# Partition-major row layout for the layer tables with remapped tail gather indices, part of the lane one-hots moved to the scalar engine, and the tail schedule counted in real tiles

A Trainium2 kernel in raw Bass, reviewed for correctness before it was run.

## The reference

~~~python
import numpy as np
import jax
import jax.numpy as jnp
def _softmax(x, axis=-1):
    return jax.nn.softmax(x, axis=axis)
def _gelu(x):
    return jax.nn.gelu(x, approximate=True)
def _silu(x):
    return jax.nn.silu(x)
def _sigmoid(x):
    return jax.nn.sigmoid(x)
def _layernorm(x, axis=-1, eps=1e-05):
    m = jnp.mean(x, axis=axis, keepdims=True)
    v = jnp.var(x, axis=axis, keepdims=True)
    return (x - m) / jnp.sqrt(v + eps)
def _scatter_add(tgt, idx, src, axis=0):
    return tgt.at[idx].add(src)
def _segment_sum(src, seg, n):
    return jax.ops.segment_sum(src, seg, n)
kernel_name = 'mk_gnn_preln_d4_gnn_r8_d9ea29'
def setup_inputs(seed: int=0):
    np.random.seed(seed)
    _w = jnp.asarray
    def _rec_inputs():
        import jax
        import jax.numpy as jnp
        _gk = jax.random.key(seed)
        x = -0.0005121 + 1.001 * jax.random.normal(jax.random.fold_in(_gk, 1), (12500, 64), jnp.float32)
        src = jax.random.randint(jax.random.fold_in(_gk, 2), (200000,), 0, 12500, jnp.int32)
        dst = jax.random.randint(jax.random.fold_in(_gk, 3), (200000,), 0, 12500, jnp.int32)
        _o = jnp.argsort(dst, stable=True)
        src = src[_o]
        dst = dst[_o]
        edge_attr_8 = -4.12889e-05 + 1 * jax.random.normal(jax.random.fold_in(_gk, 12), (200000, 8), jnp.float32)
        return (x, src, dst, edge_attr_8)
    x, src, dst, edge_attr_8 = _rec_inputs()
    def _L0_gnn_setup():
        import jax, jax.numpy as jnp
        import numpy as np
        N_NODES = 6250
        N_EDGES = 100000
        D = 64
        N_BASIS = 8
        key = jax.random.key(seed)
        ks = jax.random.split(key, 16)
        inp = {'p': jax.random.normal(ks[0], (N_NODES, D), dtype=jnp.float32), 'idx_i': jax.random.randint(ks[1], (N_EDGES,), 0, N_NODES), 'idx_j': jax.random.randint(ks[2], (N_EDGES,), 0, N_NODES), 'basis': jax.random.normal(ks[3], (N_EDGES, N_BASIS), dtype=jnp.float32), 'pp_W1': jax.random.normal(ks[4], (D, D), dtype=jnp.float32) / np.sqrt(D), 'pp_b1': jnp.zeros((D,), dtype=jnp.float32), 'pp_W2': jax.random.normal(ks[5], (D, D), dtype=jnp.float32) / np.sqrt(D), 'pp_b2': jnp.zeros((D,), dtype=jnp.float32), 'pi_W1': jax.random.normal(ks[6], (2 * D, D), dtype=jnp.float32) / np.sqrt(2 * D), 'pi_b1': jnp.zeros((D,), dtype=jnp.float32), 'pi_W2': jax.random.normal(ks[7], (D, D), dtype=jnp.float32) / np.sqrt(D), 'pi_b2': jnp.zeros((D,), dtype=jnp.float32), 'pi_W3': jax.random.normal(ks[8], (D, D * N_BASIS), dtype=jnp.float32) / np.sqrt(D), 'ii_W1': jax.random.normal(ks[9], (D, D), dtype=jnp.float32) / np.sqrt(D), 'ii_b1': jnp.zeros((D,), dtype=jnp.float32), 'ii_W2': jax.random.normal(ks[10], (D, D), dtype=jnp.float32) / np.sqrt(D), 'ii_b2': jnp.zeros((D,), dtype=jnp.float32)}
        return inp
    _L0_gnn_all = _L0_gnn_setup()
    _L0_gnn_in = {k: v for k, v in _L0_gnn_all.items() if k in ('pp_W1', 'pp_b1', 'pp_W2', 'pp_b2', 'pi_W1', 'pi_b1', 'pi_W2', 'pi_b2', 'pi_W3', 'ii_W1', 'ii_b1', 'ii_W2', 'ii_b2')}
    del _L0_gnn_all
    def _L1_gnn_setup():
        import jax, jax.numpy as jnp
        import numpy as np
        N = 12500
        D = 64
        E = 125000
        def _gcn_layer(x, src, dst, W):
            n = x.shape[0]
            deg = jax.ops.segment_sum(jnp.ones_like(dst, dtype=x.dtype), dst, num_segments=n)
            deg_inv_sqrt = jax.lax.rsqrt(deg + 1.0)
            h = x * deg_inv_sqrt[:, None]
            agg = jax.ops.segment_sum(h[src], dst, num_segments=n)
            agg = (agg + x) * deg_inv_sqrt[:, None]
            return jax.nn.relu(agg @ W.T)
        key = jax.random.key(seed)
        k1, k2, k3, k4, k5 = jax.random.split(key, 5)
        x = jax.random.normal(k1, (N, D), dtype=jnp.float32)
        edge_index = jax.random.randint(k2, (2, E), 0, N, dtype=jnp.int64)
        def xavier(k, shape):
            limit = float(np.sqrt(6.0 / (shape[0] + shape[1])))
            return jax.random.uniform(k, shape, dtype=jnp.float32, minval=-limit, maxval=limit)
        W1 = xavier(k3, (D, D))
        W2 = xavier(k4, (D, D))
        W3 = xavier(k5, (D, D))
        return {'x': x, 'edge_index': edge_index, 'W1': W1, 'W2': W2, 'W3': W3}
    _L1_gnn_all = _L1_gnn_setup()
    _L1_gnn_in = {k: v for k, v in _L1_gnn_all.items() if k in ('W1', 'W2', 'W3')}
    del _L1_gnn_all
    def _L2_gnn_setup():
        import jax, jax.numpy as jnp
        import numpy as np
        NUM_NODES = 12500
        EMB_DIM = 64
        NUM_LAYERS = 3
        NUM_EDGES = 200000
        key = jax.random.key(seed)
        k_edge, k_emb = jax.random.split(key)
        edge_index = jax.random.randint(k_edge, (2, NUM_EDGES), 0, NUM_NODES, dtype=jnp.int32)
        emb = jax.random.normal(k_emb, (NUM_NODES, EMB_DIM), dtype=jnp.float32) * 0.01
        return {'edge_index': edge_index, 'emb': emb}
    _L2_gnn_all = _L2_gnn_setup()
    _L2_gnn_in = {k: v for k, v in _L2_gnn_all.items() if k in ()}
    del _L2_gnn_all
    def _L3_gnn_setup():
        import jax, jax.numpy as jnp
        import numpy as np
        N_NODES = 12500
        N_EDGES = 200000
        D_IN = 64
        D_OUT = 64
        key = jax.random.key(seed)
        k_x, k_e, k_w1, k_b1, k_w2, k_b2 = jax.random.split(key, 6)
        x = jax.random.normal(k_x, (N_NODES, D_IN), dtype=jnp.float32)
        edge_index = jax.random.randint(k_e, (2, N_EDGES), 0, N_NODES, dtype=jnp.int64)
        s1 = 1.0 / np.sqrt(D_IN)
        s2 = 1.0 / np.sqrt(D_OUT)
        W1 = jax.random.uniform(k_w1, (D_OUT, D_IN), minval=-s1, maxval=s1, dtype=jnp.float32)
        b1 = jax.random.uniform(k_b1, (D_OUT,), minval=-s1, maxval=s1, dtype=jnp.float32)
        W2 = jax.random.uniform(k_w2, (D_OUT, D_OUT), minval=-s2, maxval=s2, dtype=jnp.float32)
        b2 = jax.random.uniform(k_b2, (D_OUT,), minval=-s2, maxval=s2, dtype=jnp.float32)
        eps = jnp.float32(0.0)
        return {'x': x, 'edge_index': edge_index, 'eps': eps, 'W1': W1, 'b1': b1, 'W2': W2, 'b2': b2}
    _L3_gnn_all = _L3_gnn_setup()
    _L3_gnn_in = {k: v for k, v in _L3_gnn_all.items() if k in ('eps', 'W1', 'b1', 'W2', 'b2')}
    del _L3_gnn_all
    return {'x': x, 'src': src, 'dst': dst, 'edge_attr_8': edge_attr_8, 'L0_gnn_pp_W1': _L0_gnn_in['pp_W1'], 'L0_gnn_pp_b1': _L0_gnn_in['pp_b1'], 'L0_gnn_pp_W2': _L0_gnn_in['pp_W2'], 'L0_gnn_pp_b2': _L0_gnn_in['pp_b2'], 'L0_gnn_pi_W1': _L0_gnn_in['pi_W1'], 'L0_gnn_pi_b1': _L0_gnn_in['pi_b1'], 'L0_gnn_pi_W2': _L0_gnn_in['pi_W2'], 'L0_gnn_pi_b2': _L0_gnn_in['pi_b2'], 'L0_gnn_pi_W3': _L0_gnn_in['pi_W3'], 'L0_gnn_ii_W1': _L0_gnn_in['ii_W1'], 'L0_gnn_ii_b1': _L0_gnn_in['ii_b1'], 'L0_gnn_ii_W2': _L0_gnn_in['ii_W2'], 'L0_gnn_ii_b2': _L0_gnn_in['ii_b2'], 'L1_gnn_W1': _L1_gnn_in['W1'], 'L1_gnn_W2': _L1_gnn_in['W2'], 'L1_gnn_W3': _L1_gnn_in['W3'], 'L3_gnn_eps': _L3_gnn_in['eps'], 'L3_gnn_W1': _L3_gnn_in['W1'], 'L3_gnn_b1': _L3_gnn_in['b1'], 'L3_gnn_W2': _L3_gnn_in['W2'], 'L3_gnn_b2': _L3_gnn_in['b2']}
def reference(x, src, dst, edge_attr_8, L0_gnn_pp_W1, L0_gnn_pp_b1, L0_gnn_pp_W2, L0_gnn_pp_b2, L0_gnn_pi_W1, L0_gnn_pi_b1, L0_gnn_pi_W2, L0_gnn_pi_b2, L0_gnn_pi_W3, L0_gnn_ii_W1, L0_gnn_ii_b1, L0_gnn_ii_W2, L0_gnn_ii_b2, L1_gnn_W1, L1_gnn_W2, L1_gnn_W3, L3_gnn_eps, L3_gnn_W1, L3_gnn_b1, L3_gnn_W2, L3_gnn_b2):
    import jax
    import jax.numpy as jnp
    def _L0_gnn_ref(p, idx_i, idx_j, basis, pp_W1, pp_b1, pp_W2, pp_b2, pi_W1, pi_b1, pi_W2, pi_b2, pi_W3, ii_W1, ii_b1, ii_W2, ii_b2):
        import jax, jax.numpy as jnp
        import numpy as np
        N_NODES = 6250
        N_EDGES = 100000
        D = 64
        N_BASIS = 8
        p1 = jnp.tanh(p @ pp_W1 + pp_b1) @ pp_W2 + pp_b2
        inter = jnp.concatenate([p1[idx_i], p1[idx_j]], axis=-1)
        inter = inter @ pi_W1 + pi_b1
        inter = inter @ pi_W2 + pi_b2
        inter = inter @ pi_W3
        inter = inter.reshape(inter.shape[0], D, N_BASIS)
        i1 = jnp.einsum('ecb,eb->ec', inter, basis)
        i1 = jnp.tanh(i1 @ ii_W1 + ii_b1) @ ii_W2 + ii_b2
        out = jax.ops.segment_sum(i1, idx_j, num_segments=p1.shape[0])
        return out
    def _L1_gnn_ref(x, edge_index, W1, W2, W3):
        import jax, jax.numpy as jnp
        import numpy as np
        N = 12500
        D = 64
        E = 125000
        def _gcn_layer(x, src, dst, W):
            n = x.shape[0]
            deg = jax.ops.segment_sum(jnp.ones_like(dst, dtype=x.dtype), dst, num_segments=n)
            deg_inv_sqrt = jax.lax.rsqrt(deg + 1.0)
            h = x * deg_inv_sqrt[:, None]
            agg = jax.ops.segment_sum(h[src], dst, num_segments=n)
            agg = (agg + x) * deg_inv_sqrt[:, None]
            return jax.nn.relu(agg @ W.T)
        src, dst = (edge_index[0], edge_index[1])
        h = _gcn_layer(x, src, dst, W1)
        h = _gcn_layer(h, src, dst, W2)
        h = _gcn_layer(h, src, dst, W3)
        return h
    def _L2_gnn_ref(edge_index, emb):
        import jax, jax.numpy as jnp
        import numpy as np
        NUM_NODES = 12500
        EMB_DIM = 64
        NUM_LAYERS = 3
        NUM_EDGES = 200000
        src, dst = (edge_index[0], edge_index[1])
        n = emb.shape[0]
        deg = jax.ops.segment_sum(jnp.ones_like(src, dtype=emb.dtype), dst, num_segments=n)
        dinv = jnp.where(deg > 0, jax.lax.rsqrt(jnp.maximum(deg, 1.0)), 0.0)
        norm = dinv[src] * dinv[dst]
        x = emb
        out = emb
        for _ in range(NUM_LAYERS):
            msgs = norm[:, None] * x[src]
            x = jax.ops.segment_sum(msgs, dst, num_segments=n)
            out = out + x
        return out / (NUM_LAYERS + 1)
    def _L3_gnn_ref(x, edge_index, eps, W1, b1, W2, b2):
        import jax, jax.numpy as jnp
        import numpy as np
        N_NODES = 12500
        N_EDGES = 200000
        D_IN = 64
        D_OUT = 64
        src = edge_index[0]
        dst = edge_index[1]
        agg = jax.ops.segment_sum(x[src], dst, num_segments=x.shape[0])
        h = (1.0 + eps) * x + agg
        h = jax.nn.relu(h @ W1.T + b1)
        h = h @ W2.T + b2
        return h
    edge_index = jnp.stack([src, dst])
    h = jnp.maximum(_layernorm(x, axis=-1), 0.0)
    x = x + _L0_gnn_ref(h, src, dst, edge_attr_8, L0_gnn_pp_W1, L0_gnn_pp_b1, L0_gnn_pp_W2, L0_gnn_pp_b2, L0_gnn_pi_W1, L0_gnn_pi_b1, L0_gnn_pi_W2, L0_gnn_pi_b2, L0_gnn_pi_W3, L0_gnn_ii_W1, L0_gnn_ii_b1, L0_gnn_ii_W2, L0_gnn_ii_b2)
    h = jnp.maximum(_layernorm(x, axis=-1), 0.0)
    x = x + _L1_gnn_ref(h, edge_index, L1_gnn_W1, L1_gnn_W2, L1_gnn_W3)
    h = jnp.maximum(_layernorm(x, axis=-1), 0.0)
    x = x + _L2_gnn_ref(edge_index, h)
    h = jnp.maximum(_layernorm(x, axis=-1), 0.0)
    x = x + _L3_gnn_ref(h, edge_index, L3_gnn_eps, L3_gnn_W1, L3_gnn_b1, L3_gnn_W2, L3_gnn_b2)
    return x
_drawn_inputs = setup_inputs
def setup_inputs(seed=0):
    import zlib
    import numpy as np
    out = dict(_drawn_inputs(seed))
    spreads = {'L0_gnn_pp_b1': (0.0, 0.1),
     'L0_gnn_pp_b2': (0.0, 0.1),
     'L0_gnn_pi_b1': (0.0, 0.1),
     'L0_gnn_pi_b2': (0.0, 0.1),
     'L0_gnn_ii_b1': (0.0, 0.1),
     'L0_gnn_ii_b2': (0.0, 0.1)}
    factors = {'L3_gnn_b1': 8.0, 'L3_gnn_b2': 3.185}
    for name, (base, spread) in spreads.items():
        noise = np.random.default_rng([zlib.crc32(name.encode()), seed]).standard_normal(out[name].shape)
        drawn = base * np.exp(spread * noise) if base else spread * noise
        out[name] = jnp.asarray(drawn.astype(out[name].dtype))
    for name, factor in factors.items():
        out[name] = (out[name] * factor).astype(out[name].dtype)
    return out
~~~

## The kernel before

This version passed the check below.

Parts that the change does not touch are left out, as marked.

~~~python
import numpy as np
import concourse.bass as bass
from concourse import mybir
from contextlib import ExitStack
F32 = mybir.dt.float32
F16 = mybir.dt.float16
F8 = mybir.dt.float8e4
U16 = mybir.dt.uint16
I32 = mybir.dt.int32
U8 = mybir.dt.uint8
ALU = mybir.AluOpType
ACT = mybir.ActivationFunctionType
AX = mybir.AxisListType
P = 128
D = 64
NB = 8
N_NODES = 12500
N_EDGES = 200000
TILES = -(-N_NODES // P)
NP = TILES * P
TAIL = N_NODES - (TILES - 1) * P
GROUPS = 7
GT = TILES // GROUPS
GC = GT * P
BANKS = 4
BC = GC // BANKS
LO = 2048.0
UC = 64
UNITS = NP // UC
BU = BC // UC
A_BYTES = UNITS * P * TILES * UC
PAIRS = TILES // 2
PARTS = [(0, 34), (34, 66), (66, 98)]
CHUNKS = len(PARTS) * BANKS
SLOTS = 3
XT = 7
BD = 5
UB = -(-UC // BD)
UP = -(-UB // 2)
CELLS = PAIRS * BD
CW = CELLS + CELLS % 2
ODD = 256.0
CODE = 2.0 ** -9
BLOCKS = UNITS * UB
BQ = -(-BLOCKS // P)
FAR = 1 << 14
W = P
ET = 8
EG = ET * P
STEPS = 98
EGROUPS = 2 * STEPS
ETILES = EGROUPS * ET
EP = ETILES * P
HG = EG // 2
HT = ET // 2
HW = W // 2
HALVES = 2 * EGROUPS
PLACED, AHEAD = 8, 4
RING = 2048
BCOLS = (EP + 2 * EG) * NB // P
BPIECE = BCOLS // 4
SEQ = EP + 3 * EG
SPAN = -(-N_EDGES // P)
DEGREE = 48
REACH = 4
KW = SPAN + DEGREE - 1 + REACH
ROWS = -(-N_EDGES // P) + 1
assert EGROUPS == UNITS and CHUNKS % SLOTS == 0 and BPIECE * 4 * P == (EP + 2 * EG) * NB and SEQ % P == 0
LAYERS = 7
FULL = 5
MIXED_BANKS = 2
DENSE_UNITS = (BANKS * FULL + MIXED_BANKS) * BU
TAIL_FROM = DENSE_UNITS * UC
TAIL_FIRST = 153
TAIL_GROUPS = EGROUPS - TAIL_FIRST
TAIL_BASE = 9600
TAIL_COLS = NP + W - TAIL_BASE
TAIL_RING = 4
HALF_NEEDS = {11: 17, 12: 31, 13: TAIL_GROUPS}
NODE_LAG = 5
NODE_TILES = (EGROUPS - 1 - NODE_LAG) // 2 + 1
COUNTS_A_PAIR = DENSE_UNITS * UP // STEPS
# ... lines 83 to 113 left out
def build(nc, w, out):
    x = w["x"]
    A = nc.dram_tensor("counts", (A_BYTES // 2,), U16, kind="Internal").ap()
    Us = nc.dram_tensor("u_source", (NP, 4 * D), F16, kind="Internal").ap()
    Ud = nc.dram_tensor("u_target", (NP + W, 4 * D), F16, kind="Internal").ap()
    B16 = nc.dram_tensor("basis_halves", (2 * NB, EP + 2 * EG), F16, kind="Internal").ap()
    ring_of = nc.dram_tensor("targets_in_ring", (SEQ,), F16, kind="Internal").ap()
    messages = nc.dram_tensor("messages", (EP, D + 1), F32, kind="Internal").ap()
    rows16 = nc.dram_tensor("feature_rows", (NP, D), F32, kind="Internal").ap()
    tables = [nc.dram_tensor(f"layer_rows{q}", (NP, 2 * D), F16, kind="Internal").ap() for q in range(2)]
    irregular = nc.dram_tensor("irregular", (1, 1), I32, kind="Internal").ap()
    G = {"messages": messages, "rows": rows16, "tables": tables, "irregular": irregular, "src": w["srcT"], "dst": w["dstT"]}
    A_units = A.rearrange("(u p k c) -> u p k c", u=UNITS, p=P, k=PAIRS)
    with ExitStack() as ctx:
        sb = lambda n, s, d: ctx.enter_context(nc.sbuf_tensor(n, s, d))
        T = {}
# ... lines 130 to 140 left out
        with ExitStack() as edge:
            esb = lambda n, s, d: edge.enter_context(nc.sbuf_tensor(n, s, d))
# ... lines 143 to 157 left out
        G["signals"] = {n: ctx.enter_context(nc.semaphore("d_" + n)) for n in LAYER_SIGNALS}
        dense(nc, T, A_units, w, out, G)
        dense_general(nc, T, w, out, G)
def prepare(nc, T, x, w, Us, Ud, B16, ring_of, irregular):
    with ExitStack() as c:
        sb = lambda n, s, d: c.enter_context(nc.sbuf_tensor(n, s, d))
        ps = lambda n, s: c.enter_context(nc.psum_tensor(n, s, F32))
        sem = lambda n: c.enter_context(nc.semaphore(n))
# ... lines 166 to 216 left out
        S = {n: sem("p_" + n) for n in (
# ... lines 218 to 285 left out
        def _(act):
# ... lines 287 to 310 left out
            with act.Fori(0, GROUPS) as g:
                act.wait_ge(S["var"], g + 1)
                nc.scalar.activation(small[:, 2, :], small[:, 2, :], ACT.Sqrt, bias=T["eps"][:, :]).then_inc(S["root"], 1)
                for b in range(4):
                    act.wait_ge(S["tp"], 4 * g + b + 1)
                    nc.scalar.copy(hT[:, 512 * b:512 * b + cols[b]], psA[0:D, b, 0:cols[b]]).then_inc(S["tp_ev"], 1)
                for b in range(4):
                    act.wait_ge(S["z1"], 4 * g + b + 1)
                    nc.scalar.activation(t1T[0:D, BC * b:BC * b + BC], psB[0:D, b, 0:BC], ACT.Tanh, bias=ppb1[:, :]).then_inc(S["z1_ev"], 1)
                act.wait_ge(S["st"], 32 * g)
                for b in range(4):
# ... lines 322 to 328 left out
            for i in range(2 * BQ // 4):
                act.wait_ge(S["turned"], i + 1)
                to = T["cell"] if i < BQ // 4 else T["lane"]
                j = i % (BQ // 4)
                nc.scalar.copy(to[:, 512 * j:512 * j + 512], (psA, psB)[i // 4 % 2][:, i % 4, :]).then_inc(S["turned_ev"], 1)
        @blk.vector
        def _(dve):
# ... lines 336 to 375 left out
            nc.vector.memset(pairs_seen[:, :], 0.0)
            ch(nc.vector.tensor_scalar(found[:, :], found[:, :], -1.0, 0.0, ALU.add, ALU.max))
            nc.vector.tensor_scalar(row_of[:, :], found[:, :], float(ROWS - 1), None, ALU.min).then_inc(S["chunk_at"], 1)
            lines = [P, BQ, P]
            ends = rec[:, :, :].rearrange("p q (e h) -> p q e h", h=2)
            start_of = first[:, :].unsqueeze(2).to_broadcast(lines)
            def find_places():
                base = samples[:, :].rearrange("p (g t) -> p g t", t=ET)[:, :, 0]
                half_base = samples[:, :].rearrange("p (g t) -> p g t", t=HT)[:, :, 0]
                ch(nc.vector.tensor_scalar(low_p[:, :], iota_p[:, :], HW - 0.5, float(HW), ALU.is_gt, ALU.mult))
                ch(nc.vector.tensor_tensor(low_p[:, :], iota_p[:, :], low_p[:, :], ALU.subtract))
                ch(nc.vector.tensor_scalar(node_i[:, :], half_base, low_p[:, :], None, ALU.add))
                ch(nc.vector.tensor_scalar(node_i[:, :], node_i[:, :], RING - 1, None, ALU.bitwise_and))
                ch(nc.vector.tensor_copy(T["nodeid"][:, :], node_i[:, :]))
                ch(nc.vector.tensor_tensor(T["dloc"][:, :].rearrange("p (g t) -> p g t", t=ET), dT[:, :].rearrange("p (g t) -> p g t", t=ET),
                                           base.unsqueeze(2).to_broadcast([P, EGROUPS, ET]), ALU.subtract))
                ch(nc.vector.tensor_copy(T["tail_dloc"][:, :], T["dloc"][:, TAIL_FIRST * ET:ETILES]))
                ch(nc.vector.tensor_scalar(faults[:, 6:7], base[:, TAIL_FIRST:TAIL_FIRST + 1], float(TAIL_BASE), None, ALU.is_lt))
                ch(nc.vector.tensor_scalar(faults[:, 7:8], base[:, TAIL_FIRST:TAIL_FIRST + 1], TAIL_FROM - 0.5, None, ALU.is_gt))
# ... lines 395 to 406 left out
            def find_records():
# ... lines 408 to 411 left out
                ch(nc.vector.tensor_reduce(out=found[:, :], in_=near[:, :, :], op=ALU.add, axis=AX.X))
                nc.vector.scalar_tensor_tensor(out=at[:, :], in0=row_of[:, :], scalar=float(P), in1=found[:, :], op0=ALU.mult, op1=ALU.add).then_inc(S["rec_at"], 1)
            def keys_in_order():
                dve.wait_ge(S["keys"], 32)
# ... lines 416 to 463 left out
            ch(nc.vector.tensor_scalar(part[:, :, :], ends[:, :, :, 0], P, None, ALU.bitwise_and))
            nc.vector.scalar_tensor_tensor(out=far[:, :, :], in0=part[:, :, :], scalar=ODD / P, in1=far[:, :, :], op0=ALU.mult, op1=ALU.add).then_inc(S["cell"], 1)
            dve.wait_ge(S["cell"], 1)
            ch(nc.vector.tensor_scalar(found[:, :], near[:, :, P - 1], BD - 0.5, None, ALU.is_lt))
            ch(nc.vector.tensor_scalar(part[:, :, :], ends[:, :, :, 0], P - 1, None, ALU.bitwise_and))
            nc.vector.tensor_copy(near[:, :, :], part[:, :, :]).then_inc(S["lane"], 1)
            ch(nc.vector.tensor_reduce(out=faults[:, 4:5], in_=found[:, :], op=ALU.max, axis=AX.X))
            nc.vector.tensor_reduce(out=faults[:, 11:12], in_=faults[:, 0:11], op=ALU.add, axis=AX.X).then_inc(S["faults"], 1)
# ... lines 472 to 478 left out
        def _(pe):
# ... lines 480 to 520 left out
            for i in range(2 * BQ // 4):
                pe.wait_ge(S["cell"] if i < BQ // 4 else S["lane"], 1)
                if i >= 8:
                    pe.wait_ge(S["turned_ev"], i - 7)
# ... lines 525 to 533 left out
def edges(nc, T, A_units, Us, Ud, B16, ring_of, w, G):
    dst_seq = w["dst_seq"]
    with ExitStack() as c:
        sb = lambda n, s, d: c.enter_context(nc.sbuf_tensor(n, s, d))
        ps = lambda n, s: c.enter_context(nc.psum_tensor(n, s, F32))
        sem = lambda n: c.enter_context(nc.semaphore(n))
# ... lines 540 to 547 left out
        to_node = two(sb, "to_node", [P, ET, HW], F32)
        gathered = two(sb, "gathered", [P, ET, 4 * D], F16)
        u = two(sb, "u", [P, HG], F32)
        msgT = two(sb, "msgT", [P, HG], F32)
        msg = two(sb, "msg", [P, ET, D + 1], F32)
        lane_hot = [sb(f"lane_hot{i}", [P, 2, P], F16) for i in range(PLACED)]
        cell_hot = [sb(f"cell_hot{i}", [P, 2, CW], F16) for i in range(PLACED)]
        unit = two(sb, "unit", [P, PAIRS, UC], U16)
        first_target = sb("first_target", [1, HALVES], I32)
        ps_b = ps("ps_b", [P, 4, HG])
        ps_u = ps("ps_u", [P, HG])
        ps_m = ps("ps_m", [P, HG])
        ps_c = ps("ps_c", [P, 512])
        ps_tw = ps("ps_tw", [P, 512])
        ps_x = ps_tw[:, 2 * P + 2 * HW:2 * P + 2 * HW + D + 1]
        ps_t, ps_w = ps_tw[:, 0:2 * P], [ps_tw[0:D + 1, 2 * P + HW * h:2 * P + HW * h + HW] for h in range(2)]
        aggT = T["aggT"]
        S = {n: sem("e_" + n) for n in ("init dst0 dst1 win0 win1 bas0 bas1 rows00 rows01 rows10 rows11 from u_done u_out b_done z_done m_done tanh t_done t_out to summed added "
                                        "placed counted emptied kept0 kept1 bases W2 nodes taken").split()}
        blk = c.enter_context(nc.Block())
        LAST = EGROUPS - 1
        def only_if_regular(eng, program):
            flag = eng.value_load(G["irregular"], min_val=0, max_val=1)
            with eng.If(flag < 1):
                program(eng)
        def counts_of(g):
            return range((COUNTS_A_PAIR * g + 1) // 2, (COUNTS_A_PAIR * (g + 1) + 1) // 2)
        def nodes_after(g):
            if g < EGROUPS:
                return [(g - NODE_LAG) // 2] if g >= NODE_LAG and (g - NODE_LAG) % 2 == 0 else []
            return [NODE_TILES + g - EGROUPS] if NODE_TILES + g - EGROUPS < TILES else []
        def nodes_before(g):
            return sum(len(nodes_after(i)) for i in range(g))
        def blocks_of(k):
            v, n = divmod(k, UP)
            return [v * UB + i for i in range(2 * n, min(2 * n + 2, UB))]
        @blk.sync
        def _(sp):
            def regular(sp):
                def load_targets(g):
                    sp.dma_start(dst_all[g % 2][:, :], ring_of[(g + 1) * EG:(g + 2) * EG].unsqueeze(0).to_broadcast([P, EG])).then_inc(S[f"dst{g % 2}"], 16)
                def bases_of(g):
                    return [sp.value_load(dst_seq[EG + (2 * g + h) * HG:EG + (2 * g + h) * HG + 1].unsqueeze(0), min_val=0, max_val=NP - 1) for h in range(2)]
                def load_windows(g, bases):
                    for h in range(2):
                        rows = Ud[bass.ds(bases[h], HW), :].rearrange("n (a d) -> a n d", a=2)
                        sp.dma_start(window[g % 2][h][:, :], rows).then_inc(S[f"win{g % 2}"], 16)
                def load_basis(g):
                    for i in range(4):
                        sp.dma_start(basis16[g % 2][32 * i:32 * i + 2 * NB, :], B16[:, g * EG:(g + 1) * EG]).then_inc(S[f"bas{g % 2}"], 16)
                sp.dma_start(first_target[:, :], w["half_first"]).then_inc(S["bases"], 16)
                sp.wait_ge(S["init"], 1)
                sp.dma_start(W2e[0:D, 0:D], w["ii_W2"]).then_inc(S["W2"], 16)
                sp.dma_start(W2e[D:D + 1, 0:D], w["ii_b2"]).then_inc(S["W2"], 16)
                for g in range(2):
                    load_targets(g)
# ... lines 604 to 611 left out
                for g in range(EGROUPS):
# ... lines 613 to 622 left out
                    for k in counts_of(g):
                        v, n = divmod(k, UP)
                        if n == UP - 1:
                            sp.wait_ge(S["emptied"], k + 1)
                            sp.dma_start(A_units[v, :, :, :].rearrange("p k c -> p (k c)"), unit[v % 2][:, :, :].rearrange("p k c -> p (k c)")).then_inc(S[f"kept{v % 2}"], 16)
                for q in range(2):
                    sp.wait_ge(S[f"kept{q}"], 16 * (DENSE_UNITS // 2))
            only_if_regular(sp, regular)
        @blk.gpsimd
# ... lines 632 to 646 left out
        def _(act):
            def regular(act):
# ... lines 649 to 654 left out
                def empty(k):
                    v, n = divmod(k, UP)
                    if n == 0 and v >= 2:
                        act.wait_ge(S[f"kept{v % 2}"], 16 * (v // 2))
                    act.wait_ge(S["counted"], k + 1)
                    at = 2 * BD * n
                    if n < UP - 1:
                        got = ps_c[:, 0:2 * CW].rearrange("p (h k) -> p h k", h=2)[:, :, 0:CELLS].rearrange("p h (k j) -> p k h j", j=BD)
                        nc.scalar.copy(unit[v % 2][:, :, at:at + 2 * BD].rearrange("p k (h j) -> p k h j", h=2), got).then_inc(S["emptied"], 1)
                    else:
                        got = ps_c[:, 0:CELLS].rearrange("p (k j) -> p k j", j=BD)
                        nc.scalar.copy(unit[v % 2][:, :, at:UC], got[:, :, 0:UC - at]).then_inc(S["emptied"], 1)
                def squash(g):
                    act.wait_ge(S["m_done"], g + 1)
                    nc.scalar.activation(msgT[g % 2][:, :], ps_m[:, :], ACT.Tanh, bias=T["bias"][:, :]).then_inc(S["tanh"], 1)
                def take_turned(g, n):
                    act.wait_ge(S["t_done"], 2 * g + n + 1)
                    to = msg[g % 2][:, :, 0:D].rearrange("p (h j) d -> p j h d", h=2)[:, 2 * n:2 * n + 2, :, :]
                    nc.scalar.copy(to, ps_t.rearrange("p (j h d) -> p j h d", j=2, h=2)).then_inc(S["t_out"], 1)
                act.wait_ge(S["init"], 1)
                for h in range(2):
                    take_u(0, h)
# ... lines 677 to 687 left out
                        take_turned(g - 1, 0)
                    for k in counts[3:4]:
                        empty(k)
                    if g:
                        take_turned(g - 1, 1)
                    if g < LAST:
                        take_u(g + 1, 1)
                    for k in counts[4:]:
                        empty(k)
                squash(LAST)
                for n in range(2):
                    take_turned(LAST, n)
            only_if_regular(act, regular)
        @blk.vector
        def _(dve):
            def regular(dve):
                nc.vector.memset(W2e[:, :], 0.0).then_inc(S["taken"], 1)
                dve.wait_ge(S["taken"], 1)
                nc.vector.memset(W2e[D:D + 1, D:D + 1], 1.0)
                nc.vector.memset(aggT[:, :], 0.0)
# ... lines 708 to 713 left out
                def place_from(g):
# ... lines 715 to 718 left out
                    for h in range(2):
                        at = slice(HG * h, HG * h + HG)
                        s = 2 * g + h
                        nc.vector.tensor_scalar(from_node[q][:, at], dst_all[q][:, at], T["nodeid"][:, s:s + 1], T["part_worth"][:, :], ALU.is_equal, ALU.mult).then_inc(S["from"], 1)
                def place_to(g):
                    if g >= 2:
                        dve.wait_ge(S["summed"], g - 1)
                    places = T["dloc"][:, g * ET:(g + 1) * ET].unsqueeze(2).to_broadcast([P, ET, HW])
                    nc.vector.tensor_tensor(to_node[g % 2][:, :, :], T["iota_w"][:, 0:HW].unsqueeze(1).to_broadcast([P, ET, HW]), places, ALU.is_equal).then_inc(S["to"], 1)
                def place_records(k):
                    if k >= DENSE_UNITS * UP:
                        return
                    if k >= PLACED:
                        dve.wait_ge(S["counted"], k - PLACED + 1)
                    for j, b in enumerate(blocks_of(k)):
                        nc.vector.tensor_scalar(lane_hot[k % PLACED][:, j, :], T["iota_n"][:, 0:P], T["lane"][:, b:b + 1], T["worth"][:, b:b + 1], ALU.is_equal, ALU.mult)
                        last = nc.vector.tensor_scalar(cell_hot[k % PLACED][:, j, :], T["iota_n"][:, :], T["cell"][:, b:b + 1], None, ALU.is_equal)
                    last.then_inc(S["placed"], 1)
                def multiply(g, h):
                    s = 2 * g + h
                    dve.wait_ge(S["u_out"], s + 1)
                    if g >= 2:
                        dve.wait_ge(S["m_done"], g - 1)
                    for p in range(2):
                        dve.wait_ge(S["b_done"], 2 * s + p + 1)
# ... lines 744 to 747 left out
                def add(g, h, base):
                    dve.wait_ge(S["added"], 2 * g + h + 1)
                    dve.wait_ge(S["summed"], g + 1)
                    if nodes_after(g):
                        dve.wait_ge(S["nodes"], nodes_before(g) + 1)
                    there = aggT[:, bass.ds(base, HW)]
                    nc.vector.tensor_tensor(there, there, ps_w[h], ALU.add).then_inc(S["added"], 1)
                def take_nodes(t):
                    dve.wait_ge(S["nodes"], t + 1)
                    nc.vector.tensor_tensor(x_sb[:, t, :], x_sb[:, t, :], ps_x[:, 0:D], ALU.add)
                    nc.vector.tensor_copy(deg[:, t:t + 1], ps_x[:, D:D + 1]).then_inc(S["taken"], 1)
                dve.wait_ge(S["bases"], 16)
                place_from(0)
                place_from(1)
# ... lines 762 to 795 left out
                    take_nodes(t)
            only_if_regular(dve, regular)
        @blk.tensor
        def _(pe):
            mm = nc.tensor.matmul
            def regular(pe):
                pe.wait_ge(S["init"], 1)
                def count(k):
                    pe.wait_ge(S["placed"], k + 1)
                    if k:
                        pe.wait_ge(S["emptied"], k)
                    for j, b in enumerate(blocks_of(k)):
                        last = mm(ps_c[:, CW * j:CW * (j + 1)], lane_hot[k % PLACED][:, j, :], cell_hot[k % PLACED][:, j, :], start=True, stop=True)
                    last.then_inc(S["counted"], 1)
                def join(g, h):
                    q, s = g % 2, 2 * g + h
                    pe.wait_ge(S[f"win{q}"], 32 * (g // 2 + 1))
                    pe.wait_ge(S["from"], s + 1)
                    if s:
# ... lines 815 to 840 left out
                def turn(g, n):
                    pe.wait_ge(S["tanh"], g + 1)
                    if n == 0:
                        pe.wait_ge(S["added"], 2 * g + 1)
                        pe.wait_ge(S["taken"], 1 + nodes_before(g))
                    else:
                        pe.wait_ge(S["t_out"], 2 * g + n)
# ... lines 848 to 852 left out
                def add_up(g, h):
                    if h == 0:
                        pe.wait_ge(S["t_out"], 2 * g + 2)
                        pe.wait_ge(S["to"], g + 1)
                    for i in range(HT):
                        last = mm(ps_w[h], msg[g % 2][:, HT * h + i, :], to_node[g % 2][:, HT * h + i, :], start=(i == 0), stop=(i == HT - 1))
                    if h:
                        last.then_inc(S["summed"], 1)
                        for t in nodes_after(g):
                            to_nodes(t).then_inc(S["nodes"], 1)
                pe.wait_ge(S["W2"], 32)
                for h in range(2):
                    join(0, h)
# ... lines 866 to 907 left out
def edges_general(nc, T, Us, Ud, w, G):
    basisT = w["basisT"]
    with ExitStack() as c:
        sb = lambda n, s, d: c.enter_context(nc.sbuf_tensor(n, s, d))
        ps = lambda n, s: c.enter_context(nc.psum_tensor(n, s, F32))
        sem = lambda n: c.enter_context(nc.semaphore(n))
# ... lines 914 to 929 left out
        V = {n: sem("v_" + n) for n in "dve basis ends rows u z m bias tanh stored back placed hot used taken passed".split()}
# ... lines 931 to 1017 left out
        def _(pe):
            mm = nc.tensor.matmul
            def general(pe):
                pe.wait_ge(V["dve"], 1)
                with pe.Fori(0, EGROUPS) as g:
# ... lines 1023 to 1031 left out
                    for h in range(2):
# ... lines 1033 to 1038 left out
                        last.then_inc(V["m"], 1)
                pe.wait_ge(V["bias"], EGROUPS)
                def add_up(n, first=False, final=False):
                    pe.wait_ge(V["back"], 32 * n + 32)
# ... lines 1043 to 1048 left out
                with pe.Fori(0, GROUPS) as group:
                    pe.wait_ge(V["taken"], BANKS * group)
                    add_up(group * EGROUPS, first=True)
                    with pe.Fori(1, EGROUPS - 1) as g:
# ... lines 1053 to 1055 left out
def after_edges(nc, T, x, w, G):
    with ExitStack() as c:
        sb = lambda n, s, d: c.enter_context(nc.sbuf_tensor(n, s, d))
        sem = lambda n: c.enter_context(nc.semaphore(n))
        W2e = sb("W2e", [D + 1, D + 1], F32)
        ps_x = c.enter_context(nc.psum_tensor("ps_x", [P, 2, 512], F32))
        half = GT // 2
        x_sb, deg = T["x"], T["deg"]
        S = {n: sem("f_" + n) for n in "w0 w x0 x used read passed".split()}
# ... lines 1065 to 1107 left out
LAYER_SIGNALS = ("w w0 wready deg1 deg2 dve var root input eaten staged tp "
                 "tp_out agg_out post read hidden hidden_out stored0 stored1 hot used added passed sums").split()
GCN, LIGHT, GIN = "gcn", "light", "gin"
KINDS = [GCN, GCN, GCN, LIGHT, LIGHT, LIGHT, GIN]
TRANSPOSING = [n for n, k in enumerate(KINDS) if k != LIGHT]
NORMS = [2, 5]
H_OUT = 2 * GROUPS
HN = GT // 2
HC = HN * P
DENSE_HALVES = DENSE_UNITS * UC // HC
BANK_UNITS = 512 // UC
LAYER_BANKS = -(-DENSE_UNITS // BANK_UNITS)
LAYER_CHUNKS = len(PARTS) * LAYER_BANKS
AGG_TILES = BANKS * 512 // P
assert LAYER_BANKS % BANKS == 0 and DENSE_UNITS * UC % HC == 0
TICKS = 2 * LAYER_CHUNKS
OWN = [n for n, k in enumerate(KINDS) if k != LIGHT]
LATE = [15, 11, 8, 6, 5, 4, 4]
def bank_units(g, b):
    return min(BANK_UNITS, DENSE_UNITS - (BANKS * g + b) * BANK_UNITS)
def last_bank(h):
    return -(-HC * (h + 1) // (BANK_UNITS * UC)) - 1
def tail_tick(n, e):
    return TICKS * n + LATE[n] + -(-(270 + 101 * (e + 1)) // 39)
def output_tick(n, h):
    if h < DENSE_HALVES:
        g, b = divmod(last_bank(h), BANKS)
        return TICKS * n + 2 * CHUNKS * g + 2 * (CHUNKS - BANKS + b + 1)
    return tail_tick(n, HALF_NEEDS[h] - 1) + 1
def own_tick(n, h):
    if n == 0:
        return 17 + h - DENSE_HALVES
    return output_tick(n - 1, h) + 5
def outputs_in_order(n):
    return sorted(range(H_OUT), key=lambda h: (output_tick(n, h), h))
OUTPUT_RANK = [{h: r for r, h in enumerate(outputs_in_order(n))} for n in range(LAYERS)]
TAILS_AT, OUTPUTS_AT, ENDS_AT, OWNS_AT = ({} for _ in range(4))
# ... lines 1145 to 1152 left out
LAST_TICK = max(max(TAILS_AT), max(OUTPUTS_AT)) + 1
def dense(nc, T, A_units, w, out, G):
    with ExitStack() as c:
        sb = lambda n, s, d: c.enter_context(nc.sbuf_tensor(n, s, d))
        sem = lambda n: c.enter_context(nc.semaphore(n))
# ... lines 1158 to 1176 left out
        WHL = [sb(f"WHL{i}", [P, D], F32) for i in range(3)]
# ... lines 1178 to 1180 left out
        ps_a = c.enter_context(nc.psum_tensor("ps_a", [P, BANKS, 512], F32))
        ps_t = c.enter_context(nc.psum_tensor("ps_t", [P, 3, 512], F32))
        ps_w = c.enter_context(nc.psum_tensor("ps_w", [P, 512], F32))[:, 0:W]
        S = dict(G["signals"])
# ... lines 1185 to 1188 left out
        slot_tiles = [sum(tail_tiles(e) for e in range(s, TAIL_GROUPS, TAIL_RING)) for s in range(TAIL_RING)]
        own_pieces = [slice(0, 4), slice(4, HN)]
        blk = c.enter_context(nc.Block())
        def only_if_regular(eng, program):
            flag = eng.value_load(G["irregular"], min_val=0, max_val=1)
            with eng.If(flag < 1):
                program(eng)
        def tiles_of(h):
            return slice(HN * h, HN * h + HN)
        def output_index(n, h):
            return H_OUT * n + OUTPUT_RANK[n][h]
        def input_index(n, h):
            return H_OUT * n + (OUTPUT_RANK[n - 1][h] if n else h)
        def chunk_of(c):
            g, j = divmod(c, CHUNKS)
            return g, j // BANKS, j % BANKS
        def banks_done(n, h):
            return LAYER_BANKS * n + last_bank(h) + 1
        def own_index(n, h):
# ... lines 1208 to 1211 left out
        def _(sp):
            def regular(sp):
# ... lines 1214 to 1227 left out
                        sp.dma_start(WHL[i][p0:p0 + D, :], w[n]).then_inc(S["w"], 16)
                for p0 in (0, D):
                    sp.dma_start(G1HL[p0:p0 + D, :], w["gin_W1T"]).then_inc(S["w"], 16)
                sp.dma_start(g1b[:, :], w["gin_b1"]).then_inc(S["w"], 16)
                sp.dma_start(eps1[:, :], w["gin_eps"].to_broadcast([P, 1])).then_inc(S["w"], 16)
                sp.dma_start(G2[0:D, :], w["gin_W2T"]).then_inc(S["w"], 16)
                sp.dma_start(G2[D:D + 1, :], w["gin_b2"]).then_inc(S["w"], 16)
                for h in range(H_OUT):
                    sp.wait_ge(S["input"], h + 1)
                    to = G["tables"][0].rearrange("(k p) d -> p k d", p=P)[:, tiles_of(h), :]
                    sp.dma_start(to, table[0][:, tiles_of(h), :]).then_inc(S["stored0"], 16)
                for tick in range(LAST_TICK):
                    n, c = divmod(tick // 2 + SLOTS, LAYER_CHUNKS)
                    if tick % 2 and n < LAYERS:
                        load(n, c)
                for q in range(2):
                    sp.wait_ge(S[f"stored{q}"], 16 * H_OUT * ((LAYERS + 1 - q) // 2))
                sp.wait_ge(S["w"], 16 * (13 + H_OUT + 1))
            only_if_regular(sp, regular)
        @blk.gpsimd
        def _(pool):
            def regular(pool):
                for h in range(H_OUT):
                    pool.wait_ge(S["own_high"], h + 1)
                    if h >= 2:
                        pool.wait_ge(S["own"], h - 1)
                    nc.gpsimd.tensor_tensor(own_lows[h % 2][:, :, :], hbs[h % 2][:, :, :], own[:, tiles_of(h), 0:D], ALU.subtract).then_inc(S["own_low"], 1)
                for n in range(LAYERS):
                    pool.wait_ge(S[f"stored{n % 2}"], 16 * H_OUT * (n // 2 + 1))
                    for e in range(TAIL_GROUPS):
# ... lines 1258 to 1262 left out
                        for i in range(tail_tiles(e)):
                            at = e * ET + i
                            pool.indirect_dma_start(got_rows[s][:, i, :], None, G["tables"][n % 2], bass.IndirectOffsetOnAxis(ap=T["tail_plan"][:, at:at + 1], axis=0)).then_inc(row_in[s], 16)
                for s in range(TAIL_RING):
                    pool.wait_ge(row_in[s], 16 * slot_tiles[s] * LAYERS)
            only_if_regular(pool, regular)
        @blk.scalar
        def _(act):
            def regular(act):
# ... lines 1272 to 1274 left out
                def root(n, small):
                    act.wait_ge(S["var"], n)
                    nc.scalar.activation(small[:, 2, :], small[:, 2, :], ACT.Sqrt, bias=T["eps"][:, :]).then_inc(S["root"], 1)
                def give_high(h):
                    act.wait_ge(S["normed"], h + 1)
                    nc.scalar.copy(table[0][:, tiles_of(h), 0:D], tmps[h % 2][:, :, :]).then_inc(S["high"], 1)
                    nc.scalar.copy(own[:, tiles_of(h), 0:D], hbs[h % 2][:, :, :]).then_inc(S["own_high"], 1)
                def give_low(h):
                    act.wait_ge(S["low"], h + 1)
                    nc.scalar.mul(table[0][:, tiles_of(h), D:2 * D], lows[h % 2][:, :, :], LO).then_inc(S["input"], 1)
                    act.wait_ge(S["own_low"], h + 1)
                    nc.scalar.mul(own[:, tiles_of(h), D:2 * D], own_lows[h % 2][:, :, :], LO).then_inc(S["own"], 1)
                def take_sums(n, c):
                    g, part, b = chunk_of(c)
# ... lines 1289 to 1298 left out
                def help_output(n, h):
                    if KINDS[n] == GIN:
                        j = OUTPUT_RANK[n][h]
                        for i, bank in enumerate((2, (output_index(n, h) + 1) % 2)):
                            act.wait_ge(S["hidden"], 2 * j + i + 1)
                            at, many = own_pieces[i].start * P, (own_pieces[i].stop - own_pieces[i].start) * P
                            nc.scalar.activation(rT[0:D, at:at + many], ps_t[0:D, bank, 0:many], ACT.Relu, bias=g1b[:, :]).then_inc(S["hidden_out"], 1)
                    if n in NORMS:
                        root(H_OUT * (1 + NORMS.index(n)) + OUTPUT_RANK[n][h] + 1, small)
                def store(n, h):
                    act.wait_ge(S["input"], input_index(n, h) + 1)
                    if n < LAYERS:
                        to = G["tables"][n % 2].rearrange("(k p) d -> p k d", p=P)[:, tiles_of(h), :]
                        act.dma_start(to, table[n % 2][:, tiles_of(h), :]).then_inc(S[f"stored{n % 2}"], 16)
                    elif h < H_OUT - 1:
                        act.dma_start(out[HC * h:HC * h + HC, :].rearrange("(k p) d -> p k d", p=P), x_sb[:, tiles_of(h), :]).then_inc(S["w"], 16)
                    else:
                        at = HC * h
                        act.dma_start(out[at:(TILES - 1) * P, :].rearrange("(k p) d -> p k d", p=P), x_sb[:, HN * h:TILES - 1, :]).then_inc(S["w"], 16)
                        act.dma_start(out[(TILES - 1) * P:N_NODES, :], x_sb[0:TAIL, TILES - 1, :]).then_inc(S["w"], 16)
                for h in range(H_OUT + 2):
                    if h < H_OUT:
# ... lines 1321 to 1340 left out
        def _(dve):
            def regular(dve):
# ... lines 1343 to 1345 left out
                def centre(h):
# ... lines 1347 to 1352 left out
                    nc.vector.tensor_reduce(out=s2, in_=sq[:, :, :], op=ALU.add, axis=AX.X).then_inc(S["var"], 1)
                def scale(h):
                    xc, small, hb, tmp = xcs[h % 2], smalls[h % 2], hbs[h % 2], tmps[h % 2]
                    s2, rstd = small[:, 2, :], small[:, 3, :]
# ... lines 1357 to 1360 left out
                    ch(nc.vector.scalar_tensor_tensor(out=hb[:, :, :], in0=xc[:, :, :], scalar=0.0, in1=rstd.unsqueeze(2).to_broadcast(wide), op0=ALU.max, op1=ALU.mult))
                    nc.vector.tensor_tensor(tmp[:, :, :], hb[:, :, :], inv1[:, tiles_of(h)].unsqueeze(2).to_broadcast(wide), ALU.mult).then_inc(S["normed"], 1)
                def leave(h):
                    dve.wait_ge(S["high"], h + 1)
                    if h >= 2:
                        dve.wait_ge(S["input"], h - 1)
                    nc.vector.tensor_tensor(lows[h % 2][:, :, :], tmps[h % 2][:, :, :], table[0][:, tiles_of(h), 0:D], ALU.subtract).then_inc(S["low"], 1)
                centre(0)
                dve.wait_ge(S["deg2"], 2)
# ... lines 1370 to 1392 left out
                def scaled(v, inv, h):
                    ch(nc.vector.tensor_tensor(tmp[:, :, :], v, inv[:, tiles_of(h)].unsqueeze(2).to_broadcast(wide), ALU.mult))
                    return tmp[:, :, :]
                def norm(h, to, n):
                    ch(centre_and_scale(nc, ch, x_sb[:, tiles_of(h), :], xc[:, :, :], sq[:, :, :], small, to, S["var"], S["root"], n))
                def give_table(n, h, v):
                    split(nc, ch, v, table[n % 2][:, tiles_of(h), :], sq[:, :, :]).then_inc(S["input"], 1)
                    dve.wait_ge(S["input"], input_index(n, h) + 1)
                def give_own(n, h, v):
# ... lines 1402 to 1593 left out
def dense_general(nc, T, w, out, G):
    with ExitStack() as c:
        sb = lambda n, s, d: c.enter_context(nc.sbuf_tensor("g_" + n, s, d))
        sem = lambda n: c.enter_context(nc.semaphore(n))
# ... lines 1598 to 1608 left out
        WHL = [sb(f"WHL{i}", [P, D], F32) for i in range(3)]
        WT = [sb(f"WT{i}", [P, D], F32) for i in range(3)]
# ... lines 1611 to 1613 left out
        ps_a = c.enter_context(nc.psum_tensor("g_ps_a", [P, BANKS, 512], F32))
        ps_t = c.enter_context(nc.psum_tensor("g_ps_t", [P, 4, 512], F32))
        S = G["signals"]
# ... lines 1617 to 1620 left out
        V = {n: sem("g_" + n) for n in "table ends rows known gathered placed hot used".split()}
        GSTEPS = ETILES // XT
# ... lines 1623 to 1720 left out
        def _(dve):
            def general(dve):
# ... lines 1723 to 1771 left out
                STEPS_OF = {"first": 9, "gcn": 4, "gcn_last": 11, "light": 4, "light_last": 9, "gin": 0}
# ... lines 1773 to 1824 left out
        def _(pe):
            def general(pe):
# ... lines 1827 to 1880 left out
                def group(n, g, before):
                    G_ = GROUPS * n + g
# ... lines 1883 to 1933 left out
def kernel(**inputs):
# ... lines 1935 to 1938 left out
    aps = {k: nc.dram_tensor("in_" + k, a.shape, mybir.dt.from_np(a.dtype), kind="ExternalInput").ap() for k, a in arrays.items()}
    out = nc.dram_tensor("out", (N_NODES, D), F32, kind="ExternalOutput").ap()
# ... lines 1941 to 1944 left out
~~~

## The change

Each half of a layer table is now stored so that a partition's seven rows lie together in DRAM. The source indices of the tail gather are rewritten once on the vector engine to match. In the edge phase, the first lane one-hot of about two count steps per edge group moves from the vector engine to the scalar engine, built as Relu(1 - |lane - iota|), and the record's worth moves to the cell one-hot. The tail schedule now counts the tiles a group really has, so the short last group is placed earlier.

~~~diff
--- before.py
+++ after.py
@@ -381,8 +381,17 @@
             start_of = first[:, :].unsqueeze(2).to_broadcast(lines)
             def find_places():
                 base = samples[:, :].rearrange("p (g t) -> p g t", t=ET)[:, :, 0]
                 half_base = samples[:, :].rearrange("p (g t) -> p g t", t=HT)[:, :, 0]
+                wide = T["tail_plan"].shape[1]
+                row, half = (T["tail_dloc"][:, :].bitcast(I32), work[:, HALVES:HALVES + wide])
+                dve.wait_ge(S["srcT"], 32)
+                ch(nc.vector.tensor_scalar(row, T["tail_plan"][:, :], 7, None, ALU.logical_shift_right))
+                ch(nc.vector.tensor_scalar(half, row, 9363.0, None, ALU.mult))
+                ch(nc.vector.tensor_scalar(half, half, 16, None, ALU.logical_shift_right))
+                ch(nc.vector.scalar_tensor_tensor(out=row, in0=half, scalar=float((P - 1) * GT // 2), in1=row, op0=ALU.mult, op1=ALU.add))
+                ch(nc.vector.tensor_scalar(T["tail_plan"][:, :], T["tail_plan"][:, :], P - 1, None, ALU.bitwise_and))
+                ch(nc.vector.scalar_tensor_tensor(out=T["tail_plan"][:, :], in0=T["tail_plan"][:, :], scalar=float(GT // 2), in1=row, op0=ALU.mult, op1=ALU.add))
                 ch(nc.vector.tensor_scalar(low_p[:, :], iota_p[:, :], HW - 0.5, float(HW), ALU.is_gt, ALU.mult))
                 ch(nc.vector.tensor_tensor(low_p[:, :], iota_p[:, :], low_p[:, :], ALU.subtract))
                 ch(nc.vector.tensor_scalar(node_i[:, :], half_base, low_p[:, :], None, ALU.add))
                 ch(nc.vector.tensor_scalar(node_i[:, :], node_i[:, :], RING - 1, None, ALU.bitwise_and))
@@ -553,8 +562,9 @@
         lane_hot = [sb(f"lane_hot{i}", [P, 2, P], F16) for i in range(PLACED)]
         cell_hot = [sb(f"cell_hot{i}", [P, 2, CW], F16) for i in range(PLACED)]
         unit = two(sb, "unit", [P, PAIRS, UC], U16)
         first_target = sb("first_target", [1, HALVES], I32)
+        away = sb("away", [P, P], F16)
         ps_b = ps("ps_b", [P, 4, HG])
         ps_u = ps("ps_u", [P, HG])
         ps_m = ps("ps_m", [P, HG])
         ps_c = ps("ps_c", [P, 512])
@@ -562,9 +572,9 @@
         ps_x = ps_tw[:, 2 * P + 2 * HW:2 * P + 2 * HW + D + 1]
         ps_t, ps_w = ps_tw[:, 0:2 * P], [ps_tw[0:D + 1, 2 * P + HW * h:2 * P + HW * h + HW] for h in range(2)]
         aggT = T["aggT"]
         S = {n: sem("e_" + n) for n in ("init dst0 dst1 win0 win1 bas0 bas1 rows00 rows01 rows10 rows11 from u_done u_out b_done z_done m_done tanh t_done t_out to summed added "
-                                        "placed counted emptied kept0 kept1 bases W2 nodes taken").split()}
+                                        "placed counted emptied kept0 kept1 bases W2 nodes taken away laned").split()}
         blk = c.enter_context(nc.Block())
         LAST = EGROUPS - 1
         def only_if_regular(eng, program):
             flag = eng.value_load(G["irregular"], min_val=0, max_val=1)
@@ -577,8 +587,10 @@
                 return [(g - NODE_LAG) // 2] if g >= NODE_LAG and (g - NODE_LAG) % 2 == 0 else []
             return [NODE_TILES + g - EGROUPS] if NODE_TILES + g - EGROUPS < TILES else []
         def nodes_before(g):
             return sum(len(nodes_after(i)) for i in range(g))
+        SCALAR_LANES = [k + AHEAD for g in range(EGROUPS) for k in counts_of(g)[2:4] if k + AHEAD < DENSE_UNITS * UP]
+        LANE_RANK = {k: r for r, k in enumerate(SCALAR_LANES)}
         def blocks_of(k):
             v, n = divmod(k, UP)
             return [v * UB + i for i in range(2 * n, min(2 * n + 2, UB))]
         @blk.sync
@@ -663,8 +675,18 @@
                         nc.scalar.copy(unit[v % 2][:, :, at:at + 2 * BD].rearrange("p k (h j) -> p k h j", h=2), got).then_inc(S["emptied"], 1)
                     else:
                         got = ps_c[:, 0:CELLS].rearrange("p (k j) -> p k j", j=BD)
                         nc.scalar.copy(unit[v % 2][:, :, at:UC], got[:, :, 0:UC - at]).then_inc(S["emptied"], 1)
+                def place_lane(k):
+                    if k not in LANE_RANK:
+                        return
+                    r = LANE_RANK[k]
+                    if k >= PLACED:
+                        act.wait_ge(S["counted"], k - PLACED + 1)
+                    b = blocks_of(k)[0]
+                    nc.scalar.activation(away[:, :], T["iota_n"][:, 0:P], ACT.Abs, bias=T["lane"][:, b:b + 1], scale=-1.0).then_inc(S["away"], 1)
+                    act.wait_ge(S["away"], r + 1)
+                    nc.scalar.activation(lane_hot[k % PLACED][:, 0, :], away[:, :], ACT.Relu, bias=1.0, scale=-1.0).then_inc(S["laned"], 1)
                 def squash(g):
                     act.wait_ge(S["m_done"], g + 1)
                     nc.scalar.activation(msgT[g % 2][:, :], ps_m[:, :], ACT.Tanh, bias=T["bias"][:, :]).then_inc(S["tanh"], 1)
                 def take_turned(g, n):
@@ -693,8 +715,10 @@
                     if g < LAST:
                         take_u(g + 1, 1)
                     for k in counts[4:]:
                         empty(k)
+                    for k in counts[2:4]:
+                        place_lane(k + AHEAD)
                 squash(LAST)
                 for n in range(2):
                     take_turned(LAST, n)
             only_if_regular(act, regular)
@@ -730,8 +754,11 @@
                         return
                     if k >= PLACED:
                         dve.wait_ge(S["counted"], k - PLACED + 1)
                     for j, b in enumerate(blocks_of(k)):
+                        if j == 0 and k in LANE_RANK:
+                            last = nc.vector.tensor_scalar(cell_hot[k % PLACED][:, j, :], T["iota_n"][:, :], T["cell"][:, b:b + 1], T["worth"][:, b:b + 1], ALU.is_equal, ALU.mult)
+                            continue
                         nc.vector.tensor_scalar(lane_hot[k % PLACED][:, j, :], T["iota_n"][:, 0:P], T["lane"][:, b:b + 1], T["worth"][:, b:b + 1], ALU.is_equal, ALU.mult)
                         last = nc.vector.tensor_scalar(cell_hot[k % PLACED][:, j, :], T["iota_n"][:, :], T["cell"][:, b:b + 1], None, ALU.is_equal)
                     last.then_inc(S["placed"], 1)
                 def multiply(g, h):
@@ -801,8 +828,10 @@
             def regular(pe):
                 pe.wait_ge(S["init"], 1)
                 def count(k):
                     pe.wait_ge(S["placed"], k + 1)
+                    if k in LANE_RANK:
+                        pe.wait_ge(S["laned"], LANE_RANK[k] + 1)
                     if k:
                         pe.wait_ge(S["emptied"], k)
                     for j, b in enumerate(blocks_of(k)):
                         last = mm(ps_c[:, CW * j:CW * (j + 1)], lane_hot[k % PLACED][:, j, :], cell_hot[k % PLACED][:, j, :], start=True, stop=True)
@@ -1127,9 +1156,10 @@
     return min(BANK_UNITS, DENSE_UNITS - (BANKS * g + b) * BANK_UNITS)
 def last_bank(h):
     return -(-HC * (h + 1) // (BANK_UNITS * UC)) - 1
 def tail_tick(n, e):
-    return TICKS * n + LATE[n] + -(-(270 + 101 * (e + 1)) // 39)
+    tiles = sum(tail_tiles(i) for i in range(e + 1))
+    return TICKS * n + LATE[n] + -(-(270 * ET + 101 * tiles) // (39 * ET))
 def output_tick(n, h):
     if h < DENSE_HALVES:
         g, b = divmod(last_bank(h), BANKS)
         return TICKS * n + 2 * CHUNKS * g + 2 * (CHUNKS - BANKS + b + 1)
@@ -1194,8 +1224,10 @@
             with eng.If(flag < 1):
                 program(eng)
         def tiles_of(h):
             return slice(HN * h, HN * h + HN)
+        def rows_of(n, h):
+            return G["tables"][n % 2][HC * h:HC * h + HC, :].rearrange("(p k) d -> p k d", k=HN)
         def output_index(n, h):
             return H_OUT * n + OUTPUT_RANK[n][h]
         def input_index(n, h):
             return H_OUT * n + (OUTPUT_RANK[n - 1][h] if n else h)
@@ -1233,9 +1265,9 @@
                 sp.dma_start(G2[0:D, :], w["gin_W2T"]).then_inc(S["w"], 16)
                 sp.dma_start(G2[D:D + 1, :], w["gin_b2"]).then_inc(S["w"], 16)
                 for h in range(H_OUT):
                     sp.wait_ge(S["input"], h + 1)
-                    to = G["tables"][0].rearrange("(k p) d -> p k d", p=P)[:, tiles_of(h), :]
+                    to = rows_of(0, h)
                     sp.dma_start(to, table[0][:, tiles_of(h), :]).then_inc(S["stored0"], 16)
                 for tick in range(LAST_TICK):
                     n, c = divmod(tick // 2 + SLOTS, LAYER_CHUNKS)
                     if tick % 2 and n < LAYERS:
@@ -1307,9 +1339,9 @@
                         root(H_OUT * (1 + NORMS.index(n)) + OUTPUT_RANK[n][h] + 1, small)
                 def store(n, h):
                     act.wait_ge(S["input"], input_index(n, h) + 1)
                     if n < LAYERS:
-                        to = G["tables"][n % 2].rearrange("(k p) d -> p k d", p=P)[:, tiles_of(h), :]
+                        to = rows_of(n, h)
                         act.dma_start(to, table[n % 2][:, tiles_of(h), :]).then_inc(S[f"stored{n % 2}"], 16)
                     elif h < H_OUT - 1:
                         act.dma_start(out[HC * h:HC * h + HC, :].rearrange("(k p) d -> p k d", p=P), x_sb[:, tiles_of(h), :]).then_inc(S["w"], 16)
                     else:
~~~

## The check

The check is the build for the chip, then a run in the instruction-level simulator with its race detector on. The run must end, and the outputs must be finite and agree with the reference within bounds. The ways it can end:

A. it passes
B. a data race: two accesses to the same memory (SBUF, PSUM or DRAM) that nothing orders, a PSUM bank conflict among them
C. a semaphore race: a wait that different increments can meet, or an increment or clear that is not ordered with a wait and can change what the wait sees
D. deadlock or hang: instructions wait on each other for ever, whether the build finds the cycle, the simulator stops, or the run times out
E. NaN or inf turns up in an output or on the way
F. wrong values: finite, but they differ from the reference by more than the check allows
G. a read of memory that was never written or still holds another tile's data, or an access out of bounds
H. the build refuses the kernel: no space, an operand or instruction that the hardware rules do not allow, or a check of the builder such as low-precision accumulation
I. the chip stops the program with an error

## The review, before the run

**Row layout.** `rows_of` puts node (tile t, partition p) at row 896h + 7p + (t - 7h), which is t + 889h + 7p with h = t // 7.
- `(P - 1) * GT // 2` is 889 and `GT // 2` is 7, so the remap gives the same row.
- `9363 >> 16` divides by 7 correctly for t up to 97: 90 gives 12.86, 91 gives 13.0009, 97 gives 13.86. The largest product, 908211, is below 2^24, so fp32 arithmetic is exact.
- Rows stay at or below 12543.
- Both stores into the tables in `dense` use `rows_of`, and the gather still waits for every store: `pool.wait_ge(S[f"stored{n % 2}"], ...)`.

**Scratch for the remap.** `row` borrows `tail_dloc`, which `find_places` fills later, and every step is wrapped in `ch`. Three things rest on lines not shown:
- `work` must be int32, at least 392 + 344 columns wide, and idle there.
- `tail_dloc` must be a 4-byte dtype for the bitcast to keep its width.
- `S["srcT"]` must reach 32 from loads that do not wait on this code.

**Lane values.** |lane - iota| is exact in fp16 for 0..127, and Relu(1 - away) is exactly 0 or 1. Moving `worth` into `cell_hot` leaves the product unchanged. Unmatched records are still zeroed by their cell.

**Handoff of `lane_hot`.**
- The ACT write waits `counted >= k - 7`, so PE has read the slot's old contents, and PE had waited `placed` for the older DVE write.
- PE waits `laned` at rank + 1. ACT visits ranks in the order of `SCALAR_LANES`.
- A later DVE write waits `counted`, which follows `laned`.
- ACT and DVE write disjoint halves of the tile.
- When `blocks_of(k)` has one block, `last` is the cell write, so `placed` still fires.

**Deadlock.** Groups hold 6 and 5 counts alternately. The scalar lanes are entries 0 and 1 of the next group after a 6, and 1 and 2 after a 5.
- PE's `count(k)` already needs `emptied >= k`. ACT's last `empty` of the group comes just before `place_lane`.
- The `counted` wait inside `place_lane` is for counts ACT has already emptied, so no new cycle forms.
- At the end, group 194 gives 1073 and 1074. Group 195 would give 1079 and 1080, which the filter drops.

**`away`, least trusted visible place.** It is one buffer used twice in a row.
- The read after write is covered by `act.wait_ge(S["away"], r + 1)`.
- The second `Abs` overwrites `away` right after the first `Relu` reads it, and no wait covers that `Relu`.
- Across groups the reuse is ordered through `laned` and `counted`. Within a group only ACT's program order protects it.
- The Trainium skill's ScalarE queue is strict FIFO, so a read followed by a write should be safe. The VectorE page's measured hazard is a read after a write.
- The code does wait between two writes by one engine (`memset(W2e)`), so a stricter detector could object here.

**Schedule.** If the last tail group has 3 tiles (200000 - 195·1024 = 320 edges), its tick moves from 119 to 117 plus `LATE`.
- Half 13's output moves from 120 to 118 plus `LATE`, so it is still after half 10 at 120 (122 at the least). Output ranks do not change.
- Tails 41 and 42 become one tick apart at 116 and 117, without a collision. Outputs one tick apart already occur (92 and 93 in layer 5).
- The own tick of half 13 falls with its output and stays before the next layer's first tail.
- `LAST_TICK` becomes 843, still past half 10's tick 840.
- `tail_tiles` must be defined at module level before `OUTPUT_RANK`. That line is not shown.

**Build.** The bias `T["lane"]` must be a dtype ACT accepts. `away` adds 256 bytes per partition and two semaphores.

Chances: A 0.69, B 0.14, C 0.02, D 0.04, E 0.01, F 0.03, G 0.02, H 0.05, I 0.00.
Forecast: A

## The result

The version failed with a data race.

~~~text
RaceCondition: Single-core race (core 0)
WRITE(away) without proper synchronization with prior op READ(away) which is Activation instruction #166, but this WRITE is only synchronized with Activation instructions through #165.
Prior Instruction I-15033 : ACT Activation wait:S[e_away]>=1 out=[dt.float16@lane_hot6_set:[[256, 128], [1, 128]]] in=[dt.float16@away_set:[[128, 128], [1, 128]], 1, -1, 0] func=ActivationFunctionType.Relu  update:S[e_laned]++1
Current Instruction I-15034 : ACT Activation out=[dt.float16@away_set:[[128, 128], [1, 128]]] in=[dt.float16@iota_n_set:[[246, 128], [1, 128]], dt.float16@lane_set+13:[[2573, 128], [1, 1]], -1, 0] func=ActivationFunctionType.Abs  update:S[e_away]++1
~~~

## The repair

A later version passed the same check. Against the failing version:

~~~diff
--- before.py
+++ after.py
@@ -677,18 +677,20 @@
                         got = ps_c[:, 0:CELLS].rearrange("p (k j) -> p k j", j=BD)
                         nc.scalar.copy(unit[v % 2][:, :, at:UC], got[:, :, 0:UC - at]).then_inc(S["emptied"], 1)
                 def place_lane(k):
                     if k not in LANE_RANK:
                         return
                     r = LANE_RANK[k]
                     if k >= PLACED:
                         act.wait_ge(S["counted"], k - PLACED + 1)
                     b = blocks_of(k)[0]
+                    if r:
+                        act.wait_ge(S["laned"], r)
                     nc.scalar.activation(away[:, :], T["iota_n"][:, 0:P], ACT.Abs, bias=T["lane"][:, b:b + 1], scale=-1.0).then_inc(S["away"], 1)
                     act.wait_ge(S["away"], r + 1)
                     nc.scalar.activation(lane_hot[k % PLACED][:, 0, :], away[:, :], ACT.Relu, bias=1.0, scale=-1.0).then_inc(S["laned"], 1)
                 def squash(g):
                     act.wait_ge(S["m_done"], g + 1)
                     nc.scalar.activation(msgT[g % 2][:, :], ps_m[:, :], ACT.Tanh, bias=T["bias"][:, :]).then_inc(S["tanh"], 1)
                 def take_turned(g, n):
                     act.wait_ge(S["t_done"], 2 * g + n + 1)
                     to = msg[g % 2][:, :, 0:D].rearrange("p (h j) d -> p j h d", h=2)[:, 2 * n:2 * n + 2, :, :]
~~~

## Why

**The fault.** The scratch tile `away` exists once: `away = sb("away", [P, P], F16)`. ACT uses it twice in a row at the end of a group, through `for k in counts[2:4]:` and `place_lane(k + AHEAD)`. Each call does three things with it:
- An Abs writes `away` and increments `S["away"]`.
- `act.wait_ge(S["away"], r + 1)` waits for that Abs.
- A Relu reads `away`, writes `lane_hot[k % PLACED][:, 0, :]` and increments `S["laned"]`.

The wait orders the Relu after its own Abs. Within a group no wait orders the next call's Abs, which overwrites `away`, after the previous call's Relu. That Relu signals `S["laned"]`, and in the failing version only PE waits for it.

**Tracing the message.** `DENSE_UNITS` is (4·5 + 2)·7 = 154 and `UP` is 7, so `COUNTS_A_PAIR` is 1078 // 98 = 11. For g = 0, `counts_of` gives 0 to 5, so `counts[2:4]` is 2 and 3 and the calls are `place_lane(6)` and `place_lane(7)`.
- For k = 6 the rank is 0. The Relu waits for `S[e_away]>=1` and writes `lane_hot6`, as printed for the prior instruction.
- For k = 7, `divmod(7, 7)` is (1, 0), so the block is 13. The printed Abs takes its bias from `lane_set+13`.
- Since 7 is less than `PLACED`, the `counted` wait is skipped. The current instruction is printed with no wait at all.

Of the two earlier instructions on `away`, ACT therefore knows only the Abs to have finished. This fits "only synchronized with Activation instructions through #165", if #165 is that Abs and #166 the Relu after it. The pair is the very first reuse of `away`.

Later groups that make both calls have the same hole. `place_lane(13)` waits for `counted` to reach 6, and `place_lane(12)`'s Relu feeds count 12, so that wait says nothing about it. From one group to the next the order holds. In group 1 ACT runs `empty(10)`, which waits for `counted` at 11. PE reached that only after `count(7)`, which waited for `laned` at 2.

**The repair.** The two added lines are `if r:` and `act.wait_ge(S["laned"], r)`. `S["laned"]` is incremented only by these Relus, so at rank r a value of r means that every earlier Relu has completed. The Abs then cannot overwrite bytes still being read.

This cures the race by adding the missing order. It cannot deadlock, because the awaited increments come from instructions earlier on ACT, whose own waits do not depend on the new one. Across groups the wait repeats an order that already held.

The repair changes nothing else. Since the later version passed, the row layout, the remap of `tail_plan`, the move of `worth`, the PE wait on `laned` and the new `tail_tick` all pass the check as written.

Two `away` tiles used by the parity of the rank would also separate the two calls of a group, by the cross-group order above (not run).

**Not settled.** The tool stopped at the first pair. The races in later groups follow from the code and appear in no message.

## On a chip

Harm on a chip is doubtful, and no run on one is shown. The Trainium skill's pages give ScalarE a strict FIFO queue, which makes an overwrite ahead of the older read unlikely, but its page "ScalarE: Activation LUTs" also says that back-to-back ACTIVATEs overlap by about 93 ns. The stale data measured in those pages on VectorE and ScalarE with no semaphore between two instructions comes from reads after writes, a ScalarE accumulator output read too early among them, so nothing shown measures this write after a read.

## The review in hindsight

The review found the exact place and chose the wrong letter. It called `away` the "least trusted visible place" and wrote that "Within a group only ACT's program order protects it". It then relied on "strict FIFO, so a read followed by a write should be safe", gave B 0.14 and forecast A.

That step answered a question about the chip, while the check asks whether a semaphore orders the two accesses. It took queue order for completion order and gave too little weight to how the kernel treats one engine elsewhere.

The code pointed to the answer. `place_lane` itself waits for ACT's own Abs with `act.wait_ge(S["away"], r + 1)`, which program order would make needless. In `prepare`, the instruction that reads `part` increments `S["cell"]`, and `dve.wait_ge(S["cell"], 1)` stands before DVE rewrites `part`, which is the same write-after-read shape. The review cited the `W2e` wait and still treated a detector's objection as the less likely outcome.

The claim that reuse across groups is ordered through `laned` and `counted` holds, and the checks of layout, lane values, deadlock and schedule agree with the later pass.

## What to carry to other kernels

When a helper with a single scratch buffer is called several times in a row on one engine, check the write of the next call against the read of the previous one, as well as the read against its own write. Try the first trips in particular, where conditions such as `if k >= PLACED` leave waits out.
